# A change to a kernel

A Trainium2 kernel in raw Bass. Each change is traced through the code before it is run; then its result is given, and at the end why.

## The inputs

From the reference program:

~~~python
kernel_name = 'mk_adaln_d1_jaxref_r4_5ee368'
~~~

The reference program's inputs, by name, type and shape:

~~~text
L0_attn_x: float32 [4, 512, 512]
L0_attn_wq: float32 [512, 3072]
L0_attn_wkv_a: float32 [512, 192]
L0_attn_wkv_b: float32 [128, 4096]
L0_attn_wo: float32 [2048, 512]
L0_ffn_wa: float32 [512, 16]
L0_ffn_rg: float32 [16, 512, 256]
L0_ffn_rgb: float32 [16, 256]
L0_ffn_rw1: float32 [16, 512, 256]
L0_ffn_rb1: float32 [16, 256]
L0_ffn_rw2: float32 [16, 256, 512]
L0_ffn_rb2: float32 [16, 512]
L0_ffn_sg: float32 [2, 512, 256]
L0_ffn_sgb: float32 [2, 256]
L0_ffn_sw1: float32 [2, 512, 256]
L0_ffn_sb1: float32 [2, 256]
L0_ffn_sw2: float32 [2, 256, 512]
L0_ffn_sb2: float32 [2, 512]
L0_c: float32 [4, 512]
L0_wmod: float32 [512, 3072]
~~~

## The kernel

This version passes the check below. Parts that the changes do not touch are left out, as marked.

~~~python
from contextlib import ExitStack
import numpy as np
import concourse.bass as bass
from concourse import mybir
ALU = mybir.AluOpType
ACT = mybir.ActivationFunctionType
AX = mybir.AxisListType
F32 = mybir.dt.float32
F32R = mybir.dt.float32r
BF16 = mybir.dt.bfloat16
I32 = mybir.dt.int32
U32 = mybir.dt.uint32
# ... lines 13 to 37 left out
        self.n += 1
        self.eng.wait_ge(self.sem, self.base + self.n)
class Kernel:
    def __init__(self, nc, ctx, ins, out):
        self.nc, self.ctx, self.out = nc, ctx, out
        self.ins = ins
        self.sems = []
        d = lambda name, shape, dt: nc.dram_tensor(name, shape, dt, kind="Internal").ap()
        self.mod_d = d("mod_d", [B, VECS * D], F32)
        self.wqk_d = d("wqk_d", [H, P, 2, DC, P], F32)
        self.hT_d = d("hT_d", [B, P, DC, 2, S], F32)
        self.cT_d = d("cT_d", [B, P, 2, S], F32)
        self.kpe_d = d("kpe_d", [B, P, 2, S], F32)
        self.c_d = d("c_d", [B, P, TB, 2, P], F32)
        self.qpe_d = d("qpe_d", [B, H * HALF // P, P, P // HALF, S], F32)
        self.mhl_d = d("mhl_d", [H // 2, P, 2, 2, D], F32)
        self.w1s_d = d("w1s_d", [NE, P, DC, 2, 2 * F], F32)
        self.w2s_d = d("w2s_d", [NE, P, FC, 2, D], F32)
        self.base_d = d("base_d", [B, TB, P, D], F32)
        self.sum_d = d("sum_d", [B, TB, P, D], F32)
        self.h2_d = d("h2_d", [B * S, D], F32)
        self.h2T_d = d("h2T_d", [P, DC, 2, S], F32)
        self.y_d = d("y_d", [NBLK * PB, D], F32)
        self.ident = self.sb("ident", [P, P], F32)
    def sb(self, name, shape, dt, ctx=None):
        return (ctx or self.ctx).enter_context(self.nc.sbuf_tensor(name, shape, dt))
    def ps(self, name, shape, dt, ctx):
        return ctx.enter_context(self.nc.psum_tensor(name, shape, dt))
# ... lines 66 to 75 stand in the diff
    for n, (sh, sl, mh, ml) in enumerate(pairs):
        nc.tensor.matmul(out, sh, mh, start=n == 0, stop=False)
        nc.tensor.matmul(out, sh, ml, start=False, stop=False)
        last = nc.tensor.matmul(out, sl, mh, start=False, stop=n == len(pairs) - 1)
    return last
class Front:
    def __init__(self, K, ctx):
        sb = lambda n, s, d: K.sb(n, s, d, ctx)
        self.x0 = sb("f_x0", [P, TB, D], F32)
        self.mask = sb("f_mask", [P, S], BF16)
        self.st = sb("f_st", [P, TB, 6], F32)
        self.mv = sb("f_mv", [P, TB, 2], F32)
        self.ve = sb("f_ve", [P, TB], F32)
        self.rs = sb("f_rs", [P, TB], F32)
        self.half = sb("f_half", [P, TB], F32)
        self.csT = sb("f_csT", [P, DC, B], F32)
        self.x_in, self.t_in = [K.sem("p_x_in0"), K.sem("p_x_in1")], K.sem("p_t_in")
        self.pch, self.dch, self.step_v = K.sem("p_pch"), K.sem("p_dch"), K.sem("p_step_v")
        self.var_ok, self.rstd_ok, self.x_n = K.sem("p_var_ok"), K.sem("p_rstd_ok"), K.sem("p_x_n")
    def stats(self, nc, dve, b, x, seen):
        ch = Chain(dve, self.dch, b * (2 * TB))
        dve.wait_ge(self.x_in[seen[0]], seen[1])
        for t in range(TB):
            ch.n += 1
            nc.vector.bn_stats(self.st[:, t], x[:, t]).then_inc(ch.sem, 1)
        dve.wait_ge(ch.sem, ch.base + ch.n)
        dve.sem_inc(self.step_v, 1)
        for t in range(TB):
# ... lines 104 to 129 left out
        self.K = K
# ... lines 131 to 166 left out
def stage_front(K, N, X, A, W, modcol):
# ... lines 168 to 174 left out
    assert NG == TB == DC == 4 and ROPE + ROPE == P and 1 + FEW * (NG + 1) == H
# ... lines 176 to 180 left out
    with ExitStack() as ctx:
# ... lines 182 to 195 left out
        tab = N.rows
# ... lines 197 to 228 left out
        def sync(sp, late):
# ... lines 230 to 282 left out
            sp.dma_start(N.rows[:, :, :], K.ins["c_rope"].rearrange("a p n -> p a n")).then_inc(t_in, 16)
# ... lines 284 to 349 left out
        def scalar(act):
# ... lines 351 to 386 left out
            for u in range(2):
                act.sem_inc(out_h[u], 16)
                act.sem_inc(out_q[u], 16)
            act.sem_inc(out_k, KST)
            act.sem_inc(out_c, 16)
# ... lines 392 to 436 left out
        def vector(dve):
# ... lines 438 to 458 left out
            def mod_row(v):
# ... lines 460 to 469 left out
                dve.sem_inc(mod_ok, 1)
# ... lines 471 to 495 left out
            dve.sem_inc(q_rd, 2)
            for credit in (r_lo, k_rd, rot):
                dve.sem_inc(credit, 1)
# ... lines 499 to 664 left out
class SecondNorm:
    def __init__(self, K, ctx):
        self.K = K
# ... lines 668 to 672 left out
        self.rows = sb("n_rows", [P, 4, D], F32)
# ... lines 674 to 679 left out
    def sems(self, pre):
# ... lines 681 to 685 left out
    def prepare(self, pool):
        nc, ins = self.K.nc, self.K.ins["L0_ffn_sb2"]
        self.chain = Chain(pool, self.pch)
        self.cleared()
# ... lines 690 to 694 left out
    def cleared(self):
        for i in range(TB):
            self.K.nc.gpsimd.memset(self.acc[:, i], 0.0).then_inc(self.acc_used, 1)
    def load(self, pool, b):
        K = self.K
        pool.dma_start(self.x[:, :, :], K.ins["L0_attn_x"][b].rearrange("(t p) n -> p t n", p=P)).then_inc(self.loaded, 16)
        pool.dma_start(self.rows[:, :, :].rearrange("p v n -> p (v n)"),
                       K.mod_d[b:b + 1, 2 * D:6 * D].broadcast_to([P, 4 * D])).then_inc(self.loaded, 16)
    def steps(self, pool, b):
        K, nc, tt = self.K, self.K.nc, self.K.nc.gpsimd.tensor_tensor
# ... lines 705 to 716 left out
        row = lambda v: lambda i: self.rows[:, v:v + 1].broadcast_to([P, 1, D])
        tile_of = lambda src: lambda i: src[:, i:i + 1]
        tiles(t, self.acc, row(0), ALU.mult, ch.sem)
        self.cleared()
# ... lines 721 to 734 left out
    def last_share(self, dve, i):
        if i == 0:
            dve.wait_ge(self.loaded, 16 * SH + 32 * B)
        self.K.nc.vector.tensor_tensor(self.acc[:, i], self.acc[:, i], self.rows[:, 0], ALU.mult)
    def last_sums(self, dve, freed):
# ... lines 740 to 742 left out
        dve.sem_inc(freed, 1)
    def last_stats(self, i):
        self.K.nc.vector.bn_stats(self.st[:, i], self.x[:, i]).then_inc(self.dch, 1)
    def last_var(self, dve):
        dve.wait_ge(self.dch, 2 * TB)
        dve.sem_inc(self.step, 1)
# ... lines 749 to 760 left out
    def last_modulated(self, dve, h, v, op, n, done=None):
        for i in range(TB):
            dve.wait_ge(self.dch, n * TB + i + 1)
            ins = self.K.nc.vector.tensor_tensor(h[:, i], h[:, i], self.rows[:, v], op).then_inc(self.dch, 1)
        if done is not None:
            dve.wait_ge(self.dch, (n + 2) * TB)
            dve.sem_inc(done, 1)
# ... lines 768 to 776 left out
    def stats(self, dve, n):
        nc = self.K.nc
        dve.wait_ge(self.dch, n * (2 * TB) + TB)
        dve.sem_inc(self.step, 1)
# ... lines 781 to 784 left out
def stage_attention(K, N, X, A, front, rotated, mask_z):
# ... lines 786 to 792 left out
    with ExitStack() as ctx:
# ... lines 794 to 831 left out
        N.sems("a_")
# ... lines 833 to 877 left out
        with nc.Block() as block:
            @block.sync
            def _(sp):
# ... lines 881 to 920 left out
                            raw(u, e + v, (q + 2) % 4, False)
                def four(m, early, phase, ends=False):
                    for v in range(2):
                        for u in range(2):
                            head(m * 4 + v * 2 + u, m, v, u, min(early + v, 4), phase, not (ends and v))
                def load_wm():
                    for u in range(2):
                        sp.dma_start(wm[:, u], K.ins["L0_wmod"].rearrange("(c p) (v n) -> v p c n", p=P, n=D)[4 + u]
                                     ).then_inc(wm_in[u], 16)
                front_sync(sp, load_wm)
                sp.wait_ge(qp, 1)
                load_w(2, 0)
                last_rows(sp)
                A.stored(sp)
                for v in range(2):
                    load_m(v, v)
                four(0, 0, 0)
                four(1, 2, 0)
                with sp.Fori(2, DBL[0] - 1) as m:
                    four(m, 4, 0)
                four(DBL[0] - 1, 4, 0)
                for m in range(*DBL):
                    four(m, 4, 1)
                with sp.Fori(DBL[1], B * H // 4 - 1) as m:
                    four(m, 4, 2)
                sp.wait_ge(ws_out[1], 32 * (EARLY // 2 + EXTRA + 1))
                sp.dma_start(hT[:, 0].rearrange("p c s n -> p (c s n)").bitcast(F32),
                             K.w1s_d[E].rearrange("p c s n -> p (c s n)")).then_inc(K.shared_in, 16)
# ... lines 949 to 954 stand in the diff
                    s = b % 2
                    pool.dma_start(hT[:, s].rearrange("p c s n -> p (c s n)").bitcast(F32),
                                   K.hT_d[b].rearrange("p c s n -> p (c s n)")).then_inc(h_in[s], 16)
                    pool.dma_start(cT[:, s].rearrange("p s n -> p (s n)").bitcast(F32),
                                   K.cT_d[b].rearrange("p s n -> p (s n)")).then_inc(b_in[s], 16)
                    pool.dma_start(kpe[:, s].rearrange("p s n -> p (s n)").bitcast(F32),
                                   K.kpe_d[b].rearrange("p s n -> p (s n)")).then_inc(b_in[s], 16)
                def load_c(b):
                    pool.dma_start(cv[:, :, :, :].rearrange("p t s n -> p (t s n)").bitcast(F32),
                                   K.c_d[b].rearrange("p t s n -> p (t s n)")).then_inc(c_in, 16)
                def signs():
                    ch, m = Chain(pool, mod_ch), mrow[:, 1]
                    pool.wait_ge(mod_ev, 2)
                    ch.after(nc.gpsimd.tensor_scalar(msgn, m, 0.0, 2.0, ALU.is_ge, ALU.mult))
                    ch.after(nc.gpsimd.tensor_scalar(msgn, msgn, -1.0, None, ALU.add))
                    ch.after(nc.gpsimd.tensor_tensor(m, m, msgn, ALU.mult))
                    ch.after(nc.gpsimd.tensor_scalar(m, m, 0.25, None, ALU.max))
                    ch.after(nc.gpsimd.tensor_tensor(m, m, msgn, ALU.mult))
                    pool.dma_start(K.mod_d[:, 4 * D:6 * D], mrow[:, :, :].rearrange("b v n -> b (v n)")).then_inc(mod_out, 16)
                front_gpsimd(pool)
                N.prepare(pool)
                signs()
                pool.wait_ge(pv, 2)
                pool.wait_ge(mod_out, 16)
                N.load(pool, 0)
                pool.wait_ge(pv, 3)
                A.stored(pool)
                load(1)
                pool.wait_ge(h_in[1], 16)
                pool.sem_inc(landed_h, 1)
                pool.wait_ge(b_in[1], 32)
                pool.sem_inc(landed, 1)
                for b in range(1, B):
                    pool.wait_ge(pv, H * b)
                    load_c(b)
                    if b + 1 < B:
                        pool.wait_ge(qp, H * b)
                        pool.wait_ge(sc, 4 * H * b)
                        load(b + 1)
                    pool.wait_ge(c_in, 16 * b)
                    pool.sem_inc(landed_c, 1)
                    pool.wait_ge(ac, b * (PAIRS * TB) + TB)
                    pool.wait_ge(N.loaded, 16 * SH + 32 * b)
                    N.steps(pool, b - 1)
                    pool.dma_start(K.base_d[b - 1].rearrange("t p n -> p t n"), N.x[:, :, :]).then_inc(N.base_out, 16)
                    if b + 1 < B:
                        pool.wait_ge(h_in[(b + 1) % 2], 16 * (b // 2 + 1))
                        pool.sem_inc(landed_h, 1)
                        pool.wait_ge(b_in[(b + 1) % 2], 32 * (b // 2 + 1))
                        pool.sem_inc(landed, 1)
                    pool.wait_ge(N.base_out, 16 * b)
                    pool.wait_ge(N.h2_out, 16 * b)
# ... lines 1007 to 1012 stand in the diff
                    for i in range(TB):
                        act.wait_ge(mx, g * 4 + i + 1)
                        nc.scalar.activation(pr[i], pr[i], ACT.Exp, bias=nmax[:, i:i + 1], scale=-1.0,
                                             accum_out=rsum[:, i:i + 1]).then_inc(ex, 1)
                def shares(g):
                    act.wait_ge(rc, g + 1)
                    for i in range(TB):
                        nc.scalar.activation(pr[i], pr[i], ACT.Copy, scale=rinv[:, i:i + 1]).then_inc(nr, 1)
                def q_high(g):
                    act.wait_ge(qp, g + 1)
                    nc.scalar.activation(qT[:, 0], psX[:, :], ACT.Copy, scale=SCALE).then_inc(q_hi, 1)
                def o_high(n, half, bank=psY[:, :]):
                    act.wait_ge(pv, n * 2 + half + 1)
                    nc.scalar.activation(oT[:, :, 0, HALF_[half][0]], two_of(bank), ACT.Copy).then_inc(o_hi, 1)
                def p_high(g, u):
                    for k, (src, dst, _) in enumerate(groups):
                        act.wait_ge(pt, g * 3 + k + 1)
                        nc.scalar.activation(pT[:, u, 0, dst], src, ACT.Copy).then_inc(p_hi, 1)
                def split_high(b, i):
                    act.wait_ge(raw_in[b], (i // 2) * 48 + 48)
                    act.wait_ge(ws_out[b], (i // 2) * 32 + 32)
                    nc.scalar.activation(ws[:, b, 0], rw[:, b], ACT.Copy).then_inc(sp_hi, 1)
                def pair(n, v, early, last, phase, _):
                    for u in range(2):
                        g = n * 2 + u
                        todo = chunks(g, u, phase)
                        exps(g)
                        if not u and early:
                            if early == 1:
                                A.stored(act)
                            o_high(n - 1, 0)
                        split_high(*todo[0])
                        shares(g)
                        if not (last and u):
                            q_high(g + 1)
                        for c in todo[1:]:
                            split_high(*c)
                        if not u and early:
                            o_high(n - 1, 1)
                        p_high(g, u)
                front_scalar(act)
                for b in range(2):
                    act.sem_inc(ws_out[b], 32)
                q_high(0)
                last_query(act)
# ... lines 1058 to 1063 stand in the diff
                front_vector(dve)
                for landed_ in (landed_h, landed, landed_c):
                    dve.sem_inc(landed_, 1)
                dve.sem_inc(o_lo, 1)
                dve.sem_inc(ac, TB)
                dve.wait_ge(mask_z, 2)
                def softmax(g, between):
                    for i in range(TB):
                        dve.wait_ge(sc, g * 4 + max(i + 1, 2))
                        dve.sem_inc(step_d, 1)
                        w = (i + 1) * P
                        nc.vector.tensor_tensor_reduce(out=pr[i], in0=score[i][:, 0:w], in1=mask[:, S - w:S], scale=-1.0,
                                                       scalar=3e38, op0=ALU.add, op1=ALU.min,
                                                       accum_out=nmax[:, i:i + 1]).then_inc(mx, 1)
                    between()
                    dve.wait_ge(ex, g * 4 + 4)
                    nc.vector.reciprocal(rinv, rsum).then_inc(rc, 1)
                def mod_row(u):
                    dve.wait_ge(mod_mm, u + 1)
                    if u:
                        nc.vector.tensor_copy(mrow[:, u], spare_bank[u]).then_inc(mod_ev, 1)
                    else:
                        nc.vector.tensor_scalar(mrow[:, u], spare_bank[u], 1.0, None, ALU.add).then_inc(mod_ev, 1)
                def q_low(g):
                    dve.wait_ge(q_hi, g + 1)
                    nc.vector.scalar_tensor_tensor(out=qT[:, 1], in0=psX[:, :], scalar=SCALE, in1=qT[:, 0].bitcast(F32),
                                                   op0=ALU.mult, op1=ALU.subtract).then_inc(q_lo, 1)
                def o_low(n, half, bank=psY[:, :]):
# ... lines 1092 to 1116 left out
                        if not (last and u):
                            q_low(g + 1)
                        if not early:
                            mod_row(u)
                        if early and not u:
                            add_out(n - 1, 0)
                        if first:
                            add_out(n - 1, 2)
                        for c in todo[1:]:
                            split_low(*c)
                        if first and not last:
                            add_out(n - 1, 3, psY[:, :])
                        if early and not u:
                            o_low(n - 1, 1)
                        p_low(g, u)
                        if norm is not None:
                            N.stats_of(dve, norm, v * 2 + u)
                            if u and v:
                                N.stats(dve, norm)
                q_low(0)
                run(dve, pair, True)
                add_out(*rest[0], ends[0])
                for half in range(2):
                    o_low(B * PAIRS - 1, half, (psY if half == 0 else psX)[:, :])
                for i, (n, t) in enumerate(rest):
                    if i == 0:
                        continue
                    add_out(n, t, ends[i % 2])
# ... lines 1145 to 1150 stand in the diff
                    pe.wait_ge(landed_h, g // H + 1)
                    pe.wait_ge(w_in[u], (g // 2) * 16 + 16)
                    pe.wait_ge(p_lo, transposed * 3 + 1)
                    h_ = lambda c, s: hT[:, bass.ds((g // H) % 2, 1), c, s].rearrange("p a n -> p (a n)")
                    split3(nc, psX[:, :], [(wqk[:, u, 0, c], wqk[:, u, 1, c], h_(c, 0), h_(c, 1))
                                           for c in range(DC)]).then_inc(qp, 1)
                def scores(g, u):
                    pe.wait_ge(landed, g // H + 1)
                    pe.wait_ge(q_lo, g + 1)
                    pe.wait_ge(q_in[u], (g // 2) * 16 + 16)
                    for i in range(TB):
                        w = (i + 1) * P
                        q = slice(i * P, (i + 1) * P)
                        out = score[i][:, 0:w]
                        k_ = lambda src, s: src[:, bass.ds((g // H) % 2, 1), s, 0:w].rearrange("p a n -> p (a n)")
                        nc.tensor.matmul(out, qT[:, 0, q], k_(cT, 0), start=True, stop=False)
                        nc.tensor.matmul(out, qT[:, 0, q], k_(cT, 1), start=False, stop=False)
                        nc.tensor.matmul(out, qT[:, 1, q], k_(cT, 0), start=False, stop=False)
                        nc.tensor.matmul(out, qpe[:, u, q], k_(kpe, 0), start=False, stop=False)
                        nc.tensor.matmul(out, qpe[:, u, q], k_(kpe, 1), start=False, stop=True).then_inc(sc, 1)
                def values(n, half, bank=psY[:, :], ahead=0):
                    pe.wait_ge(landed_c, n // PAIRS + 1)
                    pe.wait_ge(p_lo, n * 6 + 7)
                    if half == 0:
                        pe.wait_ge(ac, n * 4 + TB - ahead)
                    elif ahead == 0:
                        pe.wait_ge(o_lo, n * 2 + 2)
                    parts = [(j, i, k, cs, ps) for j, i, k in HALF_[half][1] for cs, ps in ((0, 0), (0, 1), (1, 0))]
# ... lines 1179 to 1208 left out
                            pe.wait_ge(mod_ev, 2)
                        if early:
                            if u:
                                output(n - 1, 1 - v, 1)
                            else:
                                values(n - 1, 0)
                        if not (last and u):
                            qproj(g + 1, 1 - u, g)
                        if not early:
                            mod(u)
                        if early:
                            if u:
                                output(n - 1, 1 - v, 2)
                                if not last:
                                    output(n - 1, 1 - v, 3, psY[:, :], 1)
                            else:
                                output(n - 1, 1 - v, 0)
                                values(n - 1, 1)
                        if not (last and u):
                            pe.wait_ge(q_lo, g + 2)
                        transposes(g)
                front_tensor(pe)
                pe.sem_inc(ot, 1)
                qproj(0, 0, 0)
                pe.wait_ge(*rotated)
                run(pe, pair)
                for i, (n, t) in enumerate(rest):
                    output(n, n % 2, t, ends[i % 2], 1)
# ... lines 1237 to 1242 stand in the diff
    LAST = B - 1
    RS = 3
    XS = 4
    NA = 8
    NG = 8
    NS = E + E * E + NBLK + P
    NK = NBLK + 1
    NP = 13
    JL = NBLK // XS
    with ExitStack() as ctx:
        sb = lambda n, s, d, c=ctx: K.sb(n, s, d, c)
        w2 = sb("s_w2", [P, SH, FC, 2, D], F32R)
        ring1 = sb("s_ring1", [P, B, DC, 2, S], F32R)
        ring2 = sb("s_ring2", [P, RS, FC, 2, D], F32R)
        hT = ring1
        yT = ring2[:, 1:RS].rearrange("p r f s n -> p (r f) s n")
        got = [ring1[:, n // (NG // 2) * 2].rearrange("p c s n -> p (c s) n").bitcast(F32) for n in range(NG)]
        late = ring1[:, 1]
        ys = sb("s_y", [P, 2, D], F32)
        gbr = sb("s_gb", [P, D], F32)
        with ExitStack() as own:
            lt = sb("s_lt", [2 * E, S], F32, own)
        oh = sb("s_oh", [P, XS, P], F32R)
        with ExitStack() as own:
            hx = sb("s_hx", [P, 2, TB, D], F32, own)
        with ExitStack() as own:
            xT = sb("s_xT", [P, 2, 2, DC, PB], F32R, own)
            eT = sb("s_eT", [P, 2, 2, FC, PB], F32R, own)
        bs = hx[:, 1, 2:TB].bitcast(F32R)
        at = sb("s_at", [P, NA, D], F32)
# ... lines 1273 to 1291 left out
        small = N.rows[:, 0, 0:NS]
        braw = N.rows[0:48, 1:3]
        xg = N.rows
# ... lines 1295 to 1314 left out
        before = small[:, E:E + E * E].rearrange("p (e f) -> p e f", f=E)
# ... lines 1316 to 1318 left out
        total = [N.rows, N.acc, N.t, N.x]
# ... lines 1320 to 1327 left out
        py = pl[:, 0:FC * PB]
# ... lines 1329 to 1343 left out
        pre1_in, pre2_in, rw1_in, rw2_in = many("pre1_in", RS), many("pre2_in", RS), many("rw1_in", RS), many("rw2_in", RS)
        landed1, landed2 = sem("landed1"), sem("landed2")
        x_in, tr, x_hi, x_lo = many("x_in", XS), sem("tr"), sem("x_hi"), sem("x_lo")
        bs_hi, bs_ok, oh_ok = sem("bs_hi"), sem("bs_ok"), sem("oh_ok")
        fo, eg, em, et, e_hi, e_lo = sem("fo"), sem("eg"), sem("em"), sem("et"), sem("e_hi"), sem("e_lo")
        step_e, step_p = sem("step_e"), sem("step_p")
        oo, yo_ok, y_out = sem("oo"), sem("yo_ok"), many("y_out", 2)
        r_in, s_in, g4_in = many("r_in", NT), {0: sem("s_in0"), 2: sem("s_in2")}, sem("g4_in")
        late_out, late_in = sem("late_out"), sem("late_in")
        a_ok, cch, o_ok, o_out = sem("a_ok"), sem("cch"), sem("o_ok"), many("o_out", NA)
        N.sems("s_")
        turn = lambda c, b: b * DC + c
        spot = lambda c, b: po[:, 1] if b in (1, 2) and c % 2 else (px[:, :] if b else pgf[:, c])
        def blocks(eng, step):
            for u in range(XS):
                step(0, u)
            with eng.Fori(1, JL - 1) as j:
                for u in range(XS):
                    step(j, u)
            for j in (JL - 1, JL):
                for u in range(XS):
                    if j * XS + u < NBLK:
                        step(j, u)
        def left(j, u, n):
            return not isinstance(j, int) or j * XS + u + n < NBLK
        def past(j, u, n):
            return not isinstance(j, int) or j * XS + u >= n
        tiles_m = {LAST: [[], [0], [1], [2, 3, 4, 5, 6, 7, 8]], 2: [[9], [10], [11], []]}
# ... lines 1372 to 1377 stand in the diff
                    if dst1 is not None:
                        sp.dma_start(dst1.rearrange("p c s n -> p (c s n)").bitcast(F32),
                                     K.w1s_d[e].rearrange("p c s n -> p (c s n)")).then_inc(s1, 16)
                    if dst2 is not None:
                        sp.dma_start(dst2.rearrange("p f s n -> p (f s n)").bitcast(F32),
                                     K.w2s_d[e].rearrange("p f s n -> p (f s n)")).then_inc(s2, 16)
                def sums(b):
                    sp.dma_start(bt[:, :, :], K.base_d[b].rearrange("t p n -> p t n")).then_inc(bt_in, 16)
                def gbs(b):
                    sp.dma_start(gbr[:, :], K.mod_d[b:b + 1, 5 * D:6 * D].broadcast_to([P, D])).then_inc(gb_in, 16)
# ... lines 1388 to 1397 stand in the diff
                sp.dma_start(row[:, 0:1], K.ins["c_row"]).then_inc(c_in, 16)
                sp.dma_start(trif, K.ins["c_const"][2]).then_inc(c_in, 16)
                for e in range(SH):
                    weights(None, w2[:, e], E + e, None, sw2_in[e])
                gbs(0)
                sp.wait_ge(acc_free, 1)
                sums(0)
                sp.wait_ge(h_lo, LAST * DC)
                sp.dma_start(K.h2T_d.rearrange("p c s n -> p (c s n)"),
                             hT[:, 2].rearrange("p c s n -> p (c s n)").bitcast(F32)).then_inc(late_out, 16)
                sp.wait_ge(h3_ok, 1)
                sp.dma_start(K.h2_d[LAST * S:B * S].rearrange("(t p) n -> p t n", p=P), h3[:, :, :]).then_inc(h3_out, 16)
                for p in (0, 32):
                    for n, (name, o) in enumerate((("rgb", 0), ("rb1", F))):
                        sp.dma_start(braw[p:p + E, 0, o:o + F], K.ins["L0_ffn_" + name]).then_inc(br_in, 16)
                    sp.dma_start(braw[p:p + E, 1], K.ins["L0_ffn_rb2"]).then_inc(br_in, 16)
                sp.wait_ge(up, NU)
                weights(ring1[:, 0], None, 0, pre1_in[0], None)
                keep(0)
                gbs(1)
                sp.wait_ge(bt_out, 16)
                sums(1)
                sp.wait_ge(late_out, 16)
                weights(ring1[:, 2], None, 2, pre1_in[2], None)
                sp.wait_ge(up, 2 * NU)
                weights(ring1[:, 1], None, 1, pre1_in[1], None)
                sp.wait_ge(taken, 1)
                weights(None, ring2[:, 0], 0, None, pre2_in[0])
                sp.wait_ge(pre1_in[0], 16)
                sp.sem_inc(landed1, 1)
                sp.wait_ge(pre2_in[0], 16)
                sp.sem_inc(landed2, 1)
# ... lines 1430 to 1432 left out
                for e in (1, 2):
                    sp.wait_ge(pre1_in[e], 16)
                    sp.sem_inc(landed1, 1)
                    sp.wait_ge(pre2_in[e], 16)
                    sp.sem_inc(landed2, 1)
# ... lines 1438 to 1440 left out
                def expert(e, i, s):
                    done = sp.value_load(lead[0:1, bass.ds(e - 2, 1)], min_val=1, max_val=NBLK)
                    sp.wait_ge(fo, done)
                    sp.sem_inc(step_p, 1)
# ... lines 1445 to 1450 left out
                    sp.sem_inc(landed1, 1)
                    sp.wait_ge(rw2_in[s], i * 16)
                    sp.sem_inc(landed2, 1)
# ... lines 1454 to 1459 left out
                sp.sem_inc(step_p, 1)
# ... lines 1461 to 1477 left out
            def _(pool):
# ... lines 1479 to 1490 left out
                def store(k):
                    pool.wait_ge(yo_ok, k + 1)
                    pool.dma_start(K.y_d[k * PB:(k + 1) * PB, :], yo[:, k % 2]).then_inc(y_out[k % 2], 16)
                pool.wait_ge(token_ok, 1)
                pool.wait_ge(tab_ok, 1)
                pool.wait_ge(h3_out, 16)
                load_x(0)
                pool.wait_ge(bs_ok, 1)
                for k in range(1, XS):
                    load_x(k)
                for k in range(NBLK):
                    if k + XS < NBLK:
                        pool.wait_ge(tr, k + 1)
                        load_x(k + XS)
                    if k:
                        store(k - 1)
                store(NBLK - 1)
                for v in range(2):
                    pool.wait_ge(y_out[v], 16 * ((NBLK - v + 1) // 2))
                for i, t in enumerate(turns):
                    if i >= NG:
                        pool.wait_ge(o_ok, i - NG + 1)
                    if i >= AHEAD:
                        pool.wait_ge(r_in[turns[i - AHEAD]], 32)
                    for k in range(TOP):
                        pool.indirect_dma_start(out=got[i % NG][:, i % (NG // 2) * TOP + k], out_offset=None, in_=K.y_d,
                                                in_offset=bass.IndirectOffsetOnAxis(ap=pos[:, k, t:t + 1], axis=0)
# ... lines 1518 to 1523 stand in the diff
                def logits(b):
                    act.wait_ge(lg, b + 1)
                    src = px if b == LAST else po[:, 0]
                    nc.scalar.activation(lt[:, :], src[0:2 * E, :], ACT.Copy).then_inc(lt_ok, 1)
                def gelu(b, m):
                    n = place_of[b] * NU + m
                    act.wait_ge(gate, n + 1)
                    if m >= 2 or place_of[b] == B - 1:
                        act.wait_ge(y_lo, n - 1)
                    elif b:
                        act.wait_ge(base_ok, place_of[b] * TB - 1 + m)
                    nc.scalar.activation(ys[:, m % 2], pg[:, m % 2, 0], ACT.Gelu, bias=bT[:, m % FC, m // FC:m // FC + 1]).then_inc(ge, 1)
                def y_high(b, m):
                    act.wait_ge(y_ok, place_of[b] * NU + m + 1)
                    nc.scalar.activation(yT[:, m, 0], ys[:, m % 2], ACT.Copy).then_inc(y_hi, 1)
                def affinity():
                    act.wait_ge(lg_t, B)
                    nc.scalar.activation(af, pl[:, 0:NT * E].rearrange("p (t e) -> p t e", e=E), ACT.Sigmoid).then_inc(sig, 1)
                for c in range(DC):
                    h_high(0, c)
                act.wait_ge(wa_in, 48)
                act.wait_ge(wa_zero, 1)
                nc.scalar.activation(wa[:, :, 0:E], waf[:, :, :], ACT.Copy).then_inc(wa_hi, 1)
                for m in range(2):
                    h_high(1 + m, 0)
                    h_high(1 + m, 1)
                    if m == 0:
# ... lines 1551 to 1585 left out
                def step(j, u):
                    k = j * XS + u
                    if left(j, u, 1):
# ... lines 1589 to 1592 left out
                        act.wait_ge(oo, k - 1)
                    if left(j, u, 2):
                        one_hot(k + 2, (u + 2) % XS)
                    act.wait_ge(fo, k + 1)
                    nc.scalar.activation(y2[:, u % 2], pg[:, u % 2, 0, 0:F], ACT.Gelu).then_inc(eg, 1)
                    act.wait_ge(et, k + 1)
                    if not past(j, u, 1):
                        act.wait_ge(bs_ok, 1)
                    nc.scalar.activation(eT[:, u % 2, 0], py.rearrange("p (f n) -> p f n", f=FC), ACT.Copy).then_inc(e_hi, 1)
                blocks(act, step)
                def scaled(i):
                    t = turns[i]
                    act.wait_ge(r_in[t], 32)
                    if i >= NA:
                        act.wait_ge(o_out[i % NA], 16)
                    nc.scalar.activation(at[:, i % NA], got[i % NG][:, i % (NG // 2) * TOP], ACT.Copy, scale=wt[:, 0, t:t + 1]).then_inc(a_ok, 1)
                act.wait_ge(oo, NBLK)
                for m in range(NU):
                    gelu(LAST, m)
                    y_high(LAST, m)
                    for i in tiles_m[LAST][m]:
                        scaled(i)
                for m in range(NU):
                    gelu(2, m)
                    y_high(2, m)
                    if m < NU - 1:
                        scaled(9 + m)
                for i in range(12, 16):
# ... lines 1621 to 1626 stand in the diff
                ch = Chain(dve, dch)
                def h_low(b, c):
                    dve.wait_ge(h_hi, turn(c, b) + 1)
                    tt_(hT[:, b, c, 1], spot(c, b), hT[:, b, c, 0].bitcast(F32), ALU.subtract).then_inc(h_lo, 1)
                def times(b, m):
                    n = place_of[b] * NU + m
                    dve.wait_ge(up, n + 1)
                    dve.wait_ge(ge, n + 1)
                    v.scalar_tensor_tensor(out=ys[:, m % 2], in0=pg[:, m % 2, 1], scalar=bT[:, m % FC, SH + m // FC:SH + m // FC + 1],
                                           in1=ys[:, m % 2], op0=ALU.add, op1=ALU.mult).then_inc(y_ok, 1)
                def y_low(b, m):
                    dve.wait_ge(y_hi, place_of[b] * NU + m + 1)
                    tt_(yT[:, m, 1], ys[:, m % 2], yT[:, m, 0].bitcast(F32), ALU.subtract).then_inc(y_lo, 1)
                def update(b, t):
                    n = b * TB + t
                    if t == 0:
                        dve.wait_ge(bt_in, 16 * b + 16)
                        dve.wait_ge(gb_in, 16 * b + 16)
                    dve.wait_ge(sh_o, n + 1)
                    tt_(ys[:, t % 2], po[:, t % 2], gbr[:, :], ALU.mult).then_inc(so_ok, 1)
                    dve.wait_ge(so_ok, n + 1)
                    tt_(bt[:, t], bt[:, t], ys[:, t % 2], ALU.add).then_inc(base_ok, 1)
                def constants_():
                    dve.wait_ge(c_in, 48)
                    ch.after(v.tensor_copy(tri[:, :], trif))
                    ch.after(v.tensor_scalar(ids, blk[:, 0:NT], float(P), row[:, 0:1], ALU.mult, ALU.add))
                def best(m, hot):
                    if hot is oh1:
# ... lines 1655 to 1666 left out
                def ranked():
# ... lines 1668 to 1675 left out
                    dve.sem_inc(rk_ok, 1)
# ... lines 1677 to 1697 left out
                def tables():
# ... lines 1699 to 1714 left out
                    dve.sem_inc(tab_ok, 1)
# ... lines 1716 to 1783 left out
                def rows(k, j, u):
                    dve.wait_ge(oo, k + 1)
                    if not isinstance(j, int) or j > 0:
                        dve.wait_ge(y_out[u % 2], j)
                    v.tensor_copy(yo[:, u % 2], po[:, u % 2]).then_inc(yo_ok, 1)
# ... lines 1789 to 1796 left out
                def step(j, u):
                    k = j * XS + u
                    if left(j, u, 1):
# ... lines 1800 to 1802 left out
                    if past(j, u, 1):
                        rows(k - 1, (j * 2 + (u - 1) // 2) * 16, u + 1)
# ... lines 1805 to 1811 left out
                    if isinstance(j, int) and j == JL - 1:
# ... lines 1813 to 1816 left out
                        if u == TB - 1:
                            dve.sem_inc(base3, 1)
                blocks(dve, step)
                rows(NBLK - 1, (NBLK - 1) // 2 * 16, NBLK - 1)
# ... lines 1821 to 1854 left out
                        dve.wait_ge(s_in[b], 16)
                    tt_(a, a, total[b][:, t], ALU.add).then_inc(o_ok, 1)
                    done[0] = n + 2
                def whole(i):
                    weighted(i)
                    finish(i)
                for m in range(NU):
                    times(LAST, m)
                    y_low(LAST, m)
                    if m == 1:
                        dve.wait_ge(g4_in, 16 * B)
                        dve.wait_ge(base3, 1)
                    for i in tiles_m[LAST][m]:
                        if i < 2 * TB:
                            combine([i])
                        else:
                            whole(i)
                for m in range(NU):
                    times(2, m)
                    y_low(2, m)
                    if m < NU - 1:
                        whole(9 + m)
                for i in (12, 13, 14):
                    weighted(i)
                finish(12)
                finish(13)
                weighted(15)
                finish(14)
# ... lines 1883 to 1888 stand in the diff
                        pe.wait_ge(h_lo, n if b == LAST and c else n - 1)
                    src = N.h if b in (0, LAST) else hx[:, b % 2]
                    for t in range(TB):
                        m = nc.tensor.transpose(spot(c, b)[:, t * P:(t + 1) * P], src[:, t, c * P:(c + 1) * P], K.ident[:, :])
                    m.then_inc(x_t, 1)
                def router(b):
                    pe.wait_ge(h_lo, turn(DC - 1, b) + 1)
                    if b:
                        pe.wait_ge(lt_ok, b)
                    dst = px[:, :] if b == LAST else po[:, 0]
                    for c in range(DC):
                        for s_ in range(2):
                            m = nc.tensor.matmul(dst, wa[:, c], hT[:, b, c, s_], start=c + s_ == 0, stop=c + s_ == DC)
                    m.then_inc(lg, 1)
                def by_token(b):
                    pe.wait_ge(lt_ok, b + 1)
                    for t in range(TB):
                        o = (b * TB + t) * E
                        m = nc.tensor.matmul(pl[:, o:o + E], lt[:, t * P:(t + 1) * P], two[:, :], start=True, stop=True)
                    m.then_inc(lg_t, 1)
                def first_(b, m, a, done, between=None):
                    n = place_of[b] * NU + m
                    e, f = m // FC, m % FC
                    h = late if b == 2 else hT[:, b]
                    if a == 0 and n >= 2:
                        pe.wait_ge(y_ok, n - 1)
                    if b == 0:
                        pe.wait_ge(sw1_in[e], 16)
# ... lines 1917 to 2105 left out
                part(1, 3, (1, 2))
                pe.sem_inc(step_e, 1)
                now, old = (expert(0), place(0)), None
                pe.wait_ge(bs_ok, 1)
                pe.wait_ge(y_ok, 2 * NU)
                for k in range(NBLK):
                    ahead = step(k, *now, old)
                    now, old = ahead, now
                first_(LAST, 0, 0, gate)
                pe.wait_ge(yo_ok, NBLK - 2)
                out(NBLK - 1, (NBLK - 1) % XS, *old)
                for m in range(NU):
                    if m:
                        first_(LAST, m, 0, gate)
                    first_(LAST, m, 1, up)
                closing(LAST)
                pe.wait_ge(late_in, 16)
                for m in range(NU):
                    first_(2, m, 0, gate)
                    first_(2, m, 1, up)
                closing(2)
def program(nc, ins, out):
    with ExitStack() as ctx:
        K = Kernel(nc, ctx, ins, out)
        K_N = ExitStack()
        with K_N:
            N = SecondNorm(K, K_N)
# ... lines 2133 to 2138 stand in the diff
                A = Batch(K, att, hT)
                X = Front(K, att)
                stage_attention(K, N, X, A, *stage_front(K, N, X, A, W, modcol))
            K.free_sems()
            stage_ffn(K, N, hT)
_INS = ["L0_attn_x", "L0_attn_wq", "L0_attn_wkv_a", "L0_attn_wkv_b", "L0_attn_wo", "L0_ffn_wa", "L0_ffn_rg",
        "L0_ffn_rgb", "L0_ffn_rw1", "L0_ffn_rb1", "L0_ffn_rw2", "L0_ffn_rb2", "L0_ffn_sg", "L0_ffn_sgb",
        "L0_ffn_sw1", "L0_ffn_sb1", "L0_ffn_sw2", "L0_ffn_sb2", "L0_c", "L0_wmod"]
def constants():
    inv = (np.float32(1.0) / np.float32(10000.0) ** (np.arange(HALF, dtype=np.float32) * np.float32(2.0)
                                                     / np.float32(ROPE))).astype(np.float32)
    ang = (np.arange(S, dtype=np.float32)[:, None] * inv[None, :]).astype(np.float32)
    cos, sin = np.tile(np.cos(ang).T, (P // HALF, 1)), np.tile(np.sin(ang).T, (P // HALF, 1))
    sign = np.where(np.arange(P) < ROPE, 1.0, -1.0)[:, None]
    rope = np.stack([cos * SCALE, sin * SCALE, cos, sin * sign]).astype(np.float32)
    k, m = np.arange(P)[:, None], np.arange(P)[None, :]
    const = np.stack([k == m, np.where(m > k, -1e30, 0.0), k < m]).astype(np.float32)
    e, f = np.arange(E)[:, None], np.arange(E)[None, :]
    small = np.concatenate([E - np.arange(E), (f < e).ravel(), np.arange(NBLK), np.arange(P)]).astype(np.float32)[None, :]
    row = np.arange(P, dtype=np.float32)[:, None]
    return {"c_rope": rope, "c_const": const, "c_small": small, "c_row": row}
def kernel(**inputs):
    import concourse.bacc as _bacc
    from concourse.bass_utils import run_bass_kernel_spmd as _run
    nc = _bacc.Bacc("TRN2", target_bir_lowering=False, num_devices=1)
    arrays, ins = {}, {}
    for name, a in [(n, inputs[n]) for n in _INS] + list(constants().items()):
        a = np.ascontiguousarray(a)
# ... lines 2167 to 2172 left out
~~~

## The check

Each version is built for the chip and then run in the instruction-level simulator with its race detector on. The run must end, and the outputs must be finite and agree with the reference within bounds. A version can fail by a data race, a semaphore race, a deadlock, NaN or inf, wrong values, a read of memory that it has not written, or a refusal by the build. The simulator fills memory that was never written with NaN and refuses most reads of bytes that still belong to an earlier tile.

## Change 1, to the kernel above

~~~diff
--- before.py
+++ after.py
@@ -66,10 +66,12 @@
     def sem(self, name):
         self.sems.append(self.nc.alloc_semaphore(name=name))
         return self.sems[-1]
+    def old_sems(self):
+        nums = sorted(x.num for x in self.sems)
+        assert nums == list(range(nums[0], nums[-1] + 1))
+        return range(nums[0], nums[-1] + 1)
     def free_sems(self):
-        self.nc.all_engine_barrier()
-        self.nc.clear_and_free_semaphores(self.sems)
-        self.nc.all_engine_barrier()
+        self.nc.extend_free_semaphores(list(self.old_sems()))
         self.sems = []
 def split3(nc, out, pairs):
     last = None
@@ -949,6 +951,7 @@
                 four(B * H // 4 - 1, 4, 2, True)
                 for b in range(2):
                     sp.wait_ge(ws_out[b], 32 * ((B * H + EXTRA) // 2 + 1))
+                sp.sem_inc(K.left, 1)
             @block.gpsimd
             def _(pool):
                 def load(b):
@@ -1007,6 +1010,10 @@
                     N.load(pool, b)
                 pool.dma_start(N.h[:, :, :], K.h2_d[0:S].rearrange("(t p) n -> p t n", p=P)).then_inc(K.rows_in, 16)
                 pool.wait_ge(N.loaded, 16 * SH + 32 * B)
+                pool.wait_ge(K.left, 4)
+                pool.dma_reset(K.old_sems())
+                pool.sem_clear(K.old_sems())
+                pool.sem_inc(K.cleared, 1)
             @block.scalar
             def _(act):
                 def exps(g):
@@ -1058,6 +1065,7 @@
                 run(act, pair)
                 for half in range(2):
                     o_high(B * PAIRS - 1, half, (psY if half == 0 else psX)[:, :])
+                act.sem_inc(K.left, 1)
             @block.vector
             def _(dve):
                 dve.sem_inc(p_lo, 1)
@@ -1145,6 +1153,7 @@
                     if n == B * PAIRS - 1:
                         dve.wait_ge(ac, n * 4 + t + 1 + TB)
                         N.last_share(dve, t)
+                dve.sem_inc(K.left, 1)
             @block.tensor
             def _(pe):
                 def qproj(g, u, transposed):
@@ -1237,6 +1246,7 @@
                     if i == 0:
                         values(B * PAIRS - 1, 0, ahead=1)
                         values(B * PAIRS - 1, 1, psX[:, :], 1)
+                pe.sem_inc(K.left, 1)
 def stage_ffn(K, N, w1):
     nc = K.nc
     NU = SH * FC
@@ -1372,6 +1382,7 @@
         with nc.Block() as block:
             @block.sync
             def _(sp):
+                sp.wait_ge(K.cleared, 1)
                 def rows(b, s):
                     sp.dma_start(hx[:, s], K.h2_d[b * S:(b + 1) * S].rearrange("(t p) n -> p t n", p=P)).then_inc(hx_in[s], 16)
                 def weights(dst1, dst2, e, s1, s2):
@@ -1388,10 +1399,10 @@
                 def keep(b):
                     sp.wait_ge(base_ok, b * TB + TB)
                     sp.dma_start(K.sum_d[b].rearrange("t p n -> p t n"), bt[:, :, :]).then_inc(bt_out, 16)
+                rows(1, 1)
                 sp.dma_start(waf[:, :, :], K.ins["L0_ffn_wa"].rearrange("(c p) e -> p c e", p=P)).then_inc(wa_in, 16)
                 sp.dma_start(bst[0:SH], K.ins["L0_ffn_sgb"]).then_inc(wa_in, 16)
                 sp.dma_start(bst[SH:2 * SH], K.ins["L0_ffn_sb1"]).then_inc(wa_in, 16)
-                rows(1, 1)
                 rows(2, 0)
                 weights(w1[:, 1], None, E + 1, sw1_in[1], None)
                 sp.dma_start(small, K.ins["c_small"].broadcast_to([P, NS])).then_inc(c_in, 16)
@@ -1518,6 +1529,7 @@
                                                 ).then_inc(r_in[t], 16)
             @block.scalar
             def _(act):
+                act.wait_ge(K.cleared, 1)
                 def h_high(b, c):
                     act.wait_ge(x_t, turn(c, b) + 1)
                     nc.scalar.activation(hT[:, b, c, 0], spot(c, b), ACT.Copy).then_inc(h_hi, 1)
@@ -1621,6 +1633,7 @@
                     scaled(i)
             @block.vector
             def _(dve):
+                dve.wait_ge(K.cleared, 1)
                 over = lambda a: a.unsqueeze(2).broadcast_to([P, NT, E])
                 under = lambda a: a.unsqueeze(1).broadcast_to([P, NT, E])
                 tt_, v = nc.vector.tensor_tensor, nc.vector
@@ -1883,6 +1896,7 @@
                 finish(15)
             @block.tensor
             def _(pe):
+                pe.wait_ge(K.cleared, 1)
                 def x_trans(b, c):
                     n = turn(c, b)
                     if n >= 6:
@@ -2133,6 +2147,7 @@
             with ExitStack() as own:
                 W = Weights(K, own)
             hT = K.sb("a_hT", [P, 2, DC, 2, S], F32R, K_N)
+            K.left, K.cleared = nc.alloc_semaphore(name="x_left"), nc.alloc_semaphore(name="x_cleared")
             K.rows_in, K.shared_in = nc.alloc_semaphore(name="x_rows_in"), nc.alloc_semaphore(name="x_shared_in")
             modcol = N.b2[:, 0:B * 2 * DC].rearrange("p (b v c) -> p b v c", b=B, v=2)
             with ExitStack() as att:
~~~

### Trace

1. The diff, hunk by hunk.
 - `old_sems` asserts that the numbers of `K.sems` are contiguous. `free_sems` loses both `all_engine_barrier()` calls and the clear, and only returns the numbers.
 - The tails of sync, scalar, vector and tensor in attention each add `sem_inc(K.left, 1)`.
 - The gpsimd tail adds a wait for `K.left` at 4, then `dma_reset`, `sem_clear` and `sem_inc(K.cleared, 1)`.
 - In `stage_ffn`, sync, scalar, vector and tensor begin with `wait_ge(K.cleared, 1)`.
 - `rows(1, 1)` moves ahead of the three `wa_in` loads.
 - `K.left` and `K.cleared` are allocated beside `K.rows_in` and `K.shared_in`.

2. Counts. `K.left` receives 1 from each of four engines, 4 in all, and gpsimd waits for 4. `K.cleared` receives 1 and each of the four others waits for 1. Gpsimd needs no wait of its own, because its clear precedes its FFN instructions on its sequencer. Neither semaphore is made by `K.sem`, so neither lies in the list being cleared. No circular wait: none of the four waits for `K.cleared` before its own `K.left` increment.

3. Contiguity. Are the numbers in `K.sems` unbroken? `Front` makes its semaphores after the four direct allocations. `N.sems("a_")` also comes later. The constructor of `Weights` runs before those four, and its body is not printed. If it called `K.sem`, the assert could trip. No printed line shows that, so nothing is built on it.

4. Clear against late increments. Sync ends with `wait_ge(ws_out[b], ...)` for both buffers. The last `o_hi` increments from scalar feed the closing `o_low` calls on vector. The last tensor outputs feed `add_out` on vector, whose results are met by `dve.wait_ge(ac, n * 4 + t + 1 + TB)`. Gpsimd has waited for `N.base_out`, `N.h2_out` and `N.loaded`. The two DMAs that may still run increment `K.rows_in` and `K.shared_in`, outside the cleared range. No old increment is seen to land after the clear in the printed lines.

5. The moved `rows(1, 1)`. It reads `h2_d[S:2*S]` into `hx[:, 1]`. The gpsimd loop performs `pool.wait_ge(N.h2_out, 16 * b)` in each trip, so b = 3 of B = 4 (taking B from the batch uses 0, 1, 2 and LAST) covers the three stored batches. The DMA is issued after `K.cleared`. Its destination lies in space used by attention, whose printed users are covered as in step 4. The later loads use other destinations, and its own semaphore `hx_in[1]` is unchanged. This move orders nothing less than before.

6. What does each `K.left` increment prove? The Trainium skill's page on PSUM separates engine instructions from sequencer-only ones: a semaphore increment on a trailing sequencer instruction waits only for dispatch, not for completion. The kernel follows the same rule elsewhere. `last_modulated` performs `dve.wait_ge(self.dch, (n + 2) * TB)` before `dve.sem_inc(done, 1)`. Thus each engine's last instructions must be covered by something else: a wait, a drain or a barrier.
 - Scalar: the last activations increment `o_hi`, consumed by vector.
 - Tensor: the last outputs are consumed by vector.
 - Vector: the closing loop performs `dve.wait_ge(ac, n * 4 + t + 1 + TB)` and then `N.last_share(dve, t)`. At t = 3 that is the last instruction before `dve.sem_inc(K.left, 1)`.

7. `last_share` is `tensor_tensor(self.acc[:, i], self.acc[:, i], self.rows[:, 0], ALU.mult)` with no `then_inc`. The waits on `ac` prove the earlier `add_out`, not the share that follows it. For the final call nothing follows but the new increment. So the fourth share may still be reading `N.rows[:, 0]` and writing `N.acc[:, 3]` when `K.left` reaches 4.

8. Who touches those bytes next? In the FFN, sync passes `K.cleared`, issues `rows(1, 1)`, the three `wa_in` loads, `rows(2, 0)`, `weights(w1[:, 1], ...)`, and then `sp.dma_start(small, K.ins["c_small"]...)`. Here `small = N.rows[:, 0, 0:NS]`, which is the start of the row operand of `last_share`. The printed sequence has no wait between `K.cleared` and this DMA. The only chain through the kernel's own semaphores from share 3 to this write runs through the sequencer increment of step 6. By those semaphores the read on vector and the DMA write are therefore unordered. A fixed order of issue on sync does not help, since the chain never included completion of the share.

9. Second reader. `last_sums` on vector uses `N.acc` after the share. Its body is left out, so whether it waits first is not visible. It could only wait on a semaphore that the share increments, and the share increments none. The VectorE page warns that a same-engine read after write is not made safe by the pipeline flush. This is a second exposure of the same missing completion. The removed `all_engine_barrier()` stood between both pairs.

10. Does anything else close it? The exit of `nc.Block()` might emit a drain or barrier, but the Trainium skill does not say so, and the printed code shows none. The waits for `K.cleared` in all four FFN bodies suggest that the stages may be meant to overlap there. If such a barrier exists, steps 8 and 9 are closed and the rest of the change holds.

11. Weighing. Counts, clear and the moved load hold. The unprinted `Weights` allocation is a lesser risk at build time. The finding is the unsignalled `last_share` of tile 3, racing first with the `small` DMA into `N.rows[:, 0]` and also exposed at `N.acc`. The forecast is that the race detector reports unordered accesses to that SBUF memory, with a block-exit barrier as the main way for the version to pass.

Verdict before the run: it fails with a data race (chance of passing: 42 in 100).

### Result

The version passed the check.

## Why change 1 passed

A near version failed with a semaphore race:

~~~text
SemaphoreRace: Pool (I-9029) drains, which waits for semaphore $214  to reach 16, the software DGE's count for the DMAs it queued on it, but the semaphore is at 0 after being decremented or cleared by Pool (I-1338) without a dma_reset: on hardware Pool is still waiting (dma_reset the semaphore before clearing it).
~~~

From that version to this one:

~~~diff
--- before.py
+++ after.py
@@ -1012,4 +1012,5 @@
                 pool.wait_ge(N.loaded, 16 * SH + 32 * B)
                 pool.wait_ge(K.left, 4)
+                pool.dma_reset(K.old_sems())
                 pool.sem_clear(K.old_sems())
                 pool.sem_inc(K.cleared, 1)
~~~

The most fragile place is the clear that now runs inside the attention block on Pool. Some of the attention semaphores were completion targets of Pool's own DMAs, such as `mod_out`, `c_in` and `N.base_out`. The software DGE keeps its own count of the DMAs queued on each of them.

The near version had only `pool.sem_clear(K.old_sems())`. Its message says that Pool's clear, I-1338, put `$214` back to 0 without a reset. Pool's later drain, I-9029, then still waited for that semaphore to reach 16. Which named semaphore `$214` is, the message does not say. This version differs by one line, `pool.dma_reset(K.old_sems())`, placed before the clear over the same range, and it passed. The rule comes from the message: "dma_reset the semaphore before clearing it".

The other half is when the clear happens. `pool.wait_ge(K.left, 4)` holds it until all four other engines have increased `K.left`. `sp.wait_ge(K.cleared, 1)` and its counterparts hold their FFN work until after it. Both semaphores come directly from `nc.alloc_semaphore`, not through `K.sem`, so they are not in the range being cleared. The kernel before the change made the clear through `clear_and_free_semaphores` between two all-engine barriers.

The trace in hindsight. Step 1 lists `dma_reset`, but no later step examines it. Step 4 tested the clear only against late increments, never against the count that the software DGE keeps for Pool's queued DMAs. The reset printed directly above the clear should have raised that question.

Steps 7, 8 and 11 forecast a race between `last_share` for tile 3 and the `small` DMA. The detector reported none. The share indeed has no `then_inc`, and no printed line between it and `sem_inc(K.left, 1)` waits for it. Step 10 named a barrier at block exit as a possible closure, yet step 11 still forecast the race. Completion at the block exit is the likely closure, but no run isolates it, and the pass settles nothing about the chip. Step 9 also overreached: `last_sums` could be ordered by a drain, not only by a semaphore that the share increments.

To carry over. When a change clears semaphores that Pool's software-DGE DMAs have incremented, check that `dma_reset` covers the same range before `sem_clear`, and that every user of the old semaphores has finished before it and every user of the reused numbers starts after it.
